# A change to a kernel

A Trainium2 kernel in Tile. Each change is traced through the code before it is run; then its result is given, and at the end why.

## The inputs

From the reference program:

~~~python
kernel_name = 'mk_gnn_preln_d1_gnn_r8_06bf6d'
_drawn_inputs = setup_inputs
def setup_inputs(seed: int=0):
    np.random.seed(seed)
    _w = jnp.asarray
    def _rec_inputs():
        import jax
        import jax.numpy as jnp
        _gk = jax.random.key(seed)
        x = -0.0003713 + 1 * jax.random.normal(jax.random.fold_in(_gk, 1), (12500, 256), jnp.float32)
        _s = jax.random.randint(jax.random.fold_in(_gk, 2), (100000,), 0, 12500, jnp.int32)
        _d = jax.random.randint(jax.random.fold_in(_gk, 3), (100000,), 0, 12500, jnp.int32)
        _loop = jnp.arange(12500, dtype=jnp.int32)
        src = jnp.concatenate([_s, _d, _loop])
        dst = jnp.concatenate([_d, _s, _loop])
        _o = jnp.argsort(dst, stable=True)
        src = src[_o]
        dst = dst[_o]
        edge_type_8 = jax.random.randint(jax.random.fold_in(_gk, 12), (212500,), 0, 8, jnp.int32)
        return (x, src, dst, edge_type_8)
    x, src, dst, edge_type_8 = _rec_inputs()
    def _L0_gnn_setup():
        import jax, jax.numpy as jnp
        import numpy as np
        N_NODES = 6250
        N_EDGES = 100000
        IN_FEAT = 256
        OUT_FEAT = 256
        NUM_RELS = 8
        ALPHA = 0.5
        key = jax.random.key(seed)
        k1, k2, k3, k4, k5, k6 = jax.random.split(key, 6)
        x = jax.random.normal(k1, (N_NODES, IN_FEAT), dtype=jnp.float32)
        edge_index = jax.random.randint(k2, (2, N_EDGES), 0, N_NODES, dtype=jnp.int64)
        edge_type = jax.random.randint(k3, (N_EDGES,), 0, NUM_RELS, dtype=jnp.int64)
        gain = float(np.sqrt(2.0))
        lim_w = gain * float(np.sqrt(6.0 / (IN_FEAT + OUT_FEAT)))
        weight = jax.random.uniform(k4, (NUM_RELS, IN_FEAT, OUT_FEAT), dtype=jnp.float32, minval=-lim_w, maxval=lim_w)
        loop_weight = jax.random.uniform(k5, (IN_FEAT, OUT_FEAT), dtype=jnp.float32, minval=-lim_w, maxval=lim_w)
        h_bias = jnp.zeros((OUT_FEAT,), dtype=jnp.float32)
        return {'edge_index': edge_index, 'x': x, 'edge_type': edge_type, 'weight': weight, 'h_bias': h_bias, 'loop_weight': loop_weight}
    _L0_gnn_all = _L0_gnn_setup()
    _L0_gnn_in = {k: v for k, v in _L0_gnn_all.items() if k in ('weight', 'h_bias', 'loop_weight')}
    del _L0_gnn_all
    return {'x': x, 'src': src, 'dst': dst, 'edge_type_8': edge_type_8, 'L0_gnn_weight': _L0_gnn_in['weight'], 'L0_gnn_h_bias': _L0_gnn_in['h_bias'], 'L0_gnn_loop_weight': _L0_gnn_in['loop_weight']}
def setup_inputs(seed=0):
    import zlib
    import numpy as np
    out = dict(_drawn_inputs(seed))
    spreads = {'L0_gnn_h_bias': (0.0, 0.31)}
    factors = {}
    for name, (base, spread) in spreads.items():
        noise = np.random.default_rng([zlib.crc32(name.encode()), seed]).standard_normal(out[name].shape)
        drawn = base * np.exp(spread * noise) if base else spread * noise
        out[name] = jnp.asarray(drawn.astype(out[name].dtype))
    for name, factor in factors.items():
        out[name] = (out[name] * factor).astype(out[name].dtype)
    return out
~~~

## The kernel

This version passes the check below. Parts that the changes do not touch are left out, as marked.

~~~python
import dataclasses
from contextlib import ExitStack
import concourse.bass as bass
import concourse.tile as tile
from concourse import mybir
from concourse.masks import make_identity, make_lower_triangular
from concourse._compat import with_exitstack
F32 = mybir.dt.float32
BF16 = mybir.dt.bfloat16
U8 = mybir.dt.uint8
I32 = mybir.dt.int32
AF = mybir.ActivationFunctionType
ALU = mybir.AluOpType
AX = mybir.AxisListType
PSUM = bass.MemoryType.PSUM
DRAM = bass.MemoryType.DRAM
SYNC_DEP = mybir.DependencyInfo(mybir.DependencyClass.Sync, mybir.DependencyReason.DATA)
DVE = mybir.EngineType.DVE
SP = mybir.EngineType.SP
ACT = mybir.EngineType.Activation
P = 128
EPS = 1e-5
ALPHA = 0.5
# ... lines 24 to 30 stand in the diff
SHIFT = 6
LASTS = 22
PLACES = 32
TURNS = 256
NEAR = 8
WIN = 22
REACH = ((0, 13), (5, 17))
GROUP = 128
SLOTS = 6
CLEARED = 3
RING = GROUP * SLOTS
MSGS = 66
AHEAD = 64
STARTED = 24
STEEP = 2
NARROW = 170
SLOPE = 5
NEXT = 24
CLOSE = 8
SINGLE = 28
FETCH = 4
SOURCES = 32
BY_SP = (0, 2)
HOLD = 8
FAR = 36
COUNTERS = 4
LANDINGS = 68
QUAD = 4
LEAD = 4
PAIR = 2
LAG = 1
BANKS = 4
DELAY = 6
REST = 3
SOON = 8
BATCH = 4
SHARED = 3
ROWS = 6
FIRST = 4
LATE = 8
PREP = 232
LOADED = 20
EARLY = 44
SETTLE = 4
ROOM = 5
SHARE = 1.15
OVERDUE = 24
REGS = 16
class Plan:
    def __init__(self, N, E):
        U = PAIR * P
        first = RAW * U
        self.NU = NU = -(-E // U) if E <= first else RAW + -(-(E - first) // EDGES)
        self.EU = E - (NU - 1) * U if E <= first else E - first - (NU - RAW - 1) * EDGES
        self.NB = NB = 1 + -(-max(0, NU - RAW) // P)
        self.NT = NU * PAIR - (1 if self.EU <= P else 0)
        self.rate = N / E * EDGES
        s = 6.5 * (E / 4) ** 0.5 + EDGES
        lines = [(U, 0), (EDGES, first - RAW * EDGES)]
        last = (1.05 * EDGES, 1.05 * (first - RAW * EDGES) - 0.05 * E - 0.8 * EDGES + s)
        self.low = [(a * N / E, (b - s) * N / E) for a, b in [*lines, last]]
        self.high = [(a * N / E, (b + s) * N / E) for a, b in lines]
        self.starts = list(range(0, N, GROUP))
        self.ends = self.starts[1:] + [N]
        self.NG = len(self.starts)
        self.last = [
            min([NU - 1, *(int((e + 2 - b) / a) + 1 for a, b in self.low)]) for e in self.ends]
        self.last[-1] = NU - 1
        self.first = [
            max(0, min(int((s - WIN - 2 - b) / a) for a, b in self.high) - 1) if s else 0
            for s in self.starts]
        self.blocks = [
            [k for k in range(1, NB)
             if max(a * (RAW + P * (k - 1)) + b for a, b in self.low) <= e + NEAR
             and max(a * min(NU - 1, RAW + P * k - 1) + b for a, b in self.high) + WIN + LASTS + 2 >= s]
            for s, e in zip(self.starts[::XG], self.starts[XG::XG] + [N])]
        self.typed = min([q for q, b in enumerate(self.blocks) if b], default=len(self.blocks))
        assert XG * self.typed >= SLOTS
def general_path(tc, x, src, dst, etype, bias, out, h32, w, wl, ident):
    nc = tc.nc
    N, D = x.shape
    E = src.shape[0]
    KC = D // P
    R = w.shape[2] // D
    with tc.tile_pool(name="gd", bufs=1, space=DRAM) as gd, \
# ... lines 116 to 120 left out
        before = gc.tile([P, P], F32, name="before")
        make_lower_triangular(nc, before, val=1.0, diag=False)
# ... lines 123 to 156 left out
        def edges(e0, n):
# ... lines 158 to 179 left out
            nc.vector.scalar_tensor_tensor(
                of[:n], c["s"][:n], float(R), c["t"][:n], op0=ALU.mult, op1=ALU.add)
# ... lines 182 to 189 left out
            nc.gpsimd.indirect_dma_start(
                out=acc[:, :], out_offset=bass.IndirectOffsetOnAxis(ap=to[:n, 0:1], axis=0),
                in_=ss[:n], in_offset=None, compute_op=ALU.add)
# ... lines 193 to 211 left out
):
    nc = tc.nc
    N, D = x.shape
    E = src.shape[0]
    R = weight.shape[0]
    KC = D // P
    C = R * WIN
    narrow = R * max(n for _, n in REACH)
    assert all(o + n <= WIN for o, n in REACH)
    assert KC * R * WIN <= 512
    plan = Plan(N, E)
    NT = plan.NT
    U = PAIR * P
    NU = plan.NU
    EU = plan.EU
    NB = plan.NB
    TB, SB = (R - 1).bit_length(), SHIFT
    assert R == 1 << TB and N << (TB + SB) < 1 << 24
    assert RAW <= P and RAW % REGS == 0 and WIDE - U < 1 << SB and SPAN < N and P % TURN == 0 and BEFORE + EDGES < WIDE
    scale = ALPHA**0.5
    loop_scale = (1.0 - ALPHA) ** 0.5
    dram = ctx.enter_context(tc.tile_pool(name="dram", bufs=1, space=DRAM))
    h32 = dram.tile([N, D], F32, name="h32")
    h32_bytes = h32.bitcast(U8).rearrange("n d -> (n d)").unsqueeze(0)
    const = ctx.enter_context(tc.tile_pool(name="const", bufs=1))
    ident = const.tile([P, P], F32, name="ident")
    eps = const.tile([P, 1], F32, name="eps")
    ones = const.tile([P, 1], F32, name="ones")
    w = const.tile([P, KC, R * D], F32, name="w")
    wl = const.tile([P, KC, D], F32, name="wl")
    low = const.tile([P, NB], F32, name="low")
    high = const.tile([P, NB], F32, name="high")
    counts = const.tile([P, NB], F32, name="counts")
    line = const.tile([P, XG * GROUP], F32, name="line")
    ones_b = const.tile([P, P], BF16, name="ones_b")
    zero = const.tile([P, 1], F32, name="zero")
    unused = const.tile([P, D], F32, name="unused")
    steps = const.tile([P, 1], F32, name="steps")
    most = const.tile([P, 1], F32, name="most")
    limit = const.tile([P, 1], F32, name="limit")
    flag = const.tile([1, 1], I32, name="flag")
    NK = -(-N // RING)
    wraps = const.tile([P, NK], F32, name="wraps")
    def row_of(u):
        return (0, u) if u < RAW else (1 + (u - RAW) // P, (u - RAW) % P)
    def place_of(t):
        u, i = divmod(t, PAIR)
        half = 0 if PAIR * u + 1 == NT else PAIR - 1 - i
        b, row = row_of(u)
        return b, half, row
    with ExitStack() as main:
        ring = main.enter_context(tc.tile_pool(name="ringp", bufs=1))
        acc = ring.tile([P, KC, R, RING + 2 * WIN], F32, name="acc")
        ep = main.enter_context(tc.tile_pool(name="ep", bufs=1))
        rowp = main.enter_context(tc.tile_pool(name="rowp", bufs=ROWS))
        idx = main.enter_context(tc.tile_pool(name="idx", bufs=2))
        cols = main.enter_context(tc.tile_pool(name="cols", bufs=2))
        small = main.enter_context(tc.tile_pool(name="small", bufs=4))
        msgs = main.enter_context(tc.tile_pool(name="msgs", bufs=MSGS // PAIR))
        ohs = main.enter_context(tc.tile_pool(name="ohs", bufs=2 + LEAD // QUAD))
        early = main.enter_context(tc.tile_pool(name="early", bufs=1))
        marks = main.enter_context(tc.tile_pool(name="marks", bufs=1))
        selves = main.enter_context(tc.tile_pool(name="selves", bufs=SLOTS + 1))
        types = main.enter_context(tc.tile_pool(name="types", bufs=2))
        ps_e = main.enter_context(tc.tile_pool(name="ps_e", bufs=1, space=PSUM))
        banks = [ps_e.tile([P, 512], F32, name=f"ps{i}") for i in range(BANKS)]
        ps_c = main.enter_context(tc.tile_pool(name="ps_c", bufs=1, space=PSUM))
        fixed = ps_c.tile([P, 512], F32, name="fixed")
        iota_f = fixed[:, :C]
        packed = fixed[:, C : C + WIDE].bitcast(I32)
        assert C + WIDE <= 512
        ps_d = main.enter_context(tc.tile_pool(name="ps_d", bufs=1, space=PSUM))
        pt = ps_d.tile([P, 512], F32, name="pt")
        ps_o = main.enter_context(tc.tile_pool(name="ps_o", bufs=1, space=PSUM))
        outs = [ps_o.tile([P, 2, D], F32, name=f"po{i}") for i in range(2)]
        msg, oh, offsets, kind = {}, {}, {}, {}
        firsts, stops, loops, marked, typed, gidx, col = {}, {}, {}, {}, {}, {}, {}
        added, zeroed = {}, {}
        single, fetches = {}, {SP: [], ACT: []}
        counters = [tc.alloc_semaphore(f"rows{i}") for i in range(COUNTERS)]
        fetched, summed = {}, {}
        landings = [tc.alloc_semaphore(f"landed{i}") for i in range(LANDINGS)]
        landed = {}
        state = {"h32": None}
        runs = {}
        def in_run(kind, i, last):
            name, count = runs.get(kind, (None, 0))
            key = f"{kind}{count}"
            if last:
                if name is not None:
                    tc.declare_fence(i.ins, group=key)
                runs[kind] = (None, count + 1)
            else:
                tc.no_tile_sem_insts.add(i.ins.name)
                tc.add_to_no_dep_group(key, i.ins)
                runs[kind] = (key, count)
            return i
        def load_indices(b):
            nat = {name: ep.tile([P, WIDE + 1], I32, name=f"nat_{name}") for name in "std"}
            if b == 0:
                for name, a in (("s", src), ("d", dst), ("t", etype)):
                    nc.sync.dma_start(nat[name][:, :U], bass.AP(
                        tensor=a.tensor, offset=a.offset, ap=[[U, P], [1, U]]))
                return nat
            rows_ = min(P, NU - RAW - (b - 1) * P)
            first = RAW * U + (b - 1) * P * EDGES
            begins = [first + r * EDGES - BEFORE for r in range(rows_)]
            full = sum(e + WIDE + 1 <= E for e in begins)
            spans = [first + k * SPAN for k in range(-(-rows_ // TURN))]
            nat["spans"] = small.tile([P, 2], I32, name="spans")
            if b == NB - 1:
                for name in "std":
                    nc.vector.memset(nat[name], N if name == "d" else 0)
                nc.vector.memset(nat["spans"][:, 0:1], 0)
                nc.vector.memset(nat["spans"][:, 1:2], N + SPAN - (E - spans[-1]))
            for name, a, more in (("s", src, 0), ("d", dst, 1), ("t", etype, 0)):
                if full:
                    nc.sync.dma_start(nat[name][:full, : WIDE + more], bass.AP(
                        tensor=a.tensor, offset=a.offset + begins[0],
                        ap=[[EDGES, full], [1, WIDE + more]]))
                for r in range(full, rows_):
                    n = min(WIDE + more, E - begins[r])
                    nc.sync.dma_start(
                        nat[name][r : r + 1, :n],
                        a[begins[r] : begins[r] + n].rearrange("(p q) -> p q", p=1))
            queue = nc.scalar if b > 1 else nc.sync
            for k, e in enumerate(spans):
                n = min(TURN, rows_ - k * TURN)
                both = 2 if e + SPAN < E else 1
                queue.dma_start(nat["spans"][k * TURN : k * TURN + n, :both], bass.AP(
                    tensor=dst.tensor, offset=dst.offset + e, ap=[[0, n], [SPAN, both]]))
            return nat
        def turned(got, cols, to):
            def turn():
                for i in range(PAIR):
                    half = slice(i * P, (i + 1) * P)
                    in_run("turns", nc.tensor.transpose(
                        pt[:, half], got[cols][:, half], ident), i == PAIR - 1)
            return [lambda: shared(
                turn, [(2, lambda: nc.vector.tensor_copy(to(), pt[:, :U]))], wait=SETTLE)]
        def work_tile(got, name, tag, dtype=F32):
            got[name] = ep.tile(
                [P, U if tag == 3 else WIDE], dtype, tag=f"work{tag}", name=name)
            return got[name]
        def core(got, name):
            return got[name][:, BEFORE : BEFORE + EDGES]
        def kept_sources(b, got):
            def keep():
                single[b] = idx.tile([P, P], I32, name="single")
                nc.vector.tensor_single_scalar(
# ... lines 362 to 371 left out
        def sources(b, got):
# ... lines 373 to 380 left out
            def spans():
                got["from_"] = small.tile([P, 1], F32, name="from_")
                nc.vector.tensor_tensor(got["from_"], got["spans"][:, 0:1], steps, op=ALU.add)
# ... lines 384 to 386 left out
                nc.vector.tensor_scalar(
                    got["kept"], got["kept"], most, limit if b == NB - 1 else float(U),
                    op0=ALU.add, op1=ALU.min)
            def stays():
                nc.vector.tensor_scalar(
                    work_tile(got, "stay", 1), got["rise"], 0.0, None, op0=ALU.is_equal)
                firsts[b] = small.tile([P, 1], F32, name="firsts")
                nc.vector.tensor_copy(firsts[b], got["d"][:, BEFORE : BEFORE + 1])
            def shifts():
                nc.vector.scalar_tensor_tensor(
                    work_tile(got, "code", 2), got["d"][:, :WIDE], got["from_"], got["stay"],
                    op0=ALU.subtract, op1=ALU.mult)
            def codes():
                nc.vector.scalar_tensor_tensor(
                    got["code"], got["code"], float(R), got["t"][:, :WIDE], op0=ALU.mult, op1=ALU.add)
            def packs():
                nc.vector.scalar_tensor_tensor(
                    packed, got["s"][:, :WIDE], float(1 << (TB + SB)), got["code"],
                    op0=ALU.mult, op1=ALU.add)
            def unpacks():
                nc.vector.tensor_single_scalar(
                    work_tile(got, "from", 5, I32)[:, :U], packed[:, :U], TB + SB,
                    op=ALU.logical_shift_right)
                nc.vector.tensor_scalar(
                    work_tile(got, "sf", 2)[:, :U], got["from"][:, :U], 0.0, float(N - 1),
                    op0=ALU.max, op1=ALU.min)
                nc.vector.tensor_single_scalar(
                    work_tile(got, "rest", 3, I32)[:, :U], packed[:, :U], (1 << (TB + SB)) - 1,
                    op=ALU.bitwise_and)
            return [rises, spans, stays, shifts, codes, packs, *compacted(got, TB, SB, WIDE), unpacks,
                    *turned(got, "sf", lambda: gidx.setdefault(b, idx.tile([P, U], I32, name="gidx"))),
                    *kept_sources(b, got)]
        def last_edges(b, got):
            if b == 0:
                return []
            def selves_():
                nc.vector.tensor_tensor(
                    work_tile(got, "same", 5)[:, :EDGES], core(got, "s"), core(got, "d"),
                    op=ALU.is_equal)
            def ends():
                nc.vector.scalar_tensor_tensor(
                    work_tile(got, "end", 2)[:, :EDGES], core(got, "rise"), 1.0, got["same"][:, :EDGES],
                    op0=ALU.is_equal, op1=ALU.mult)
            def moves():
                nc.vector.scalar_tensor_tensor(
                    core(got, "rise"), core(got, "d"), firsts[b], line[:, :EDGES],
                    op0=ALU.subtract, op1=ALU.subtract)
            def codes():
                nc.vector.scalar_tensor_tensor(
                    core(got, "rise"), core(got, "rise"), -2.0 * R, core(got, "t"),
                    op0=ALU.mult, op1=ALU.add)
            def packs():
                nc.vector.scalar_tensor_tensor(
                    packed[:, :EDGES], core(got, "rise"), 1.0, got["end"][:, :EDGES],
                    op0=ALU.add, op1=ALU.mult)
            def number():
                got["ends"] = small.tile([P, 1], F32, name="number")
                nc.vector.tensor_reduce(got["ends"], got["end"][:, :EDGES], AX.X, ALU.add)
                stops[b] = small.tile([P, 1], F32, name="ends")
                nc.vector.tensor_tensor(stops[b], firsts[b], got["ends"], op=ALU.add)
            def kept():
                nc.vector.tensor_single_scalar(
                    work_tile(got, "kinds", 5, I32)[:, :LASTS], packed[:, :LASTS], 2 * R - 1,
                    op=ALU.bitwise_and)
                loops[b] = small.tile([P, 2, PLACES + LASTS], BF16, name="loops")
                nc.vector.memset(loops[b][:, 0, LASTS:PLACES], 0.0)
                nc.vector.scalar_tensor_tensor(
                    loops[b][:, 0, :LASTS], line[:, :LASTS], got["ends"], got["kinds"][:, :LASTS],
                    op0=ALU.is_lt, op1=ALU.mult)
            def begins():
                at = small.tile([P, LASTS], I32, name="at")
                nc.vector.tensor_scalar(at, line[:, :LASTS], firsts[b], None, op0=ALU.add)
                nc.vector.tensor_single_scalar(at, at, TURNS - 1, op=ALU.bitwise_and)
                nc.vector.tensor_copy(loops[b][:, 0, PLACES:], at)
                nc.vector.tensor_scalar(
                    loops[b][:, 1, :], loops[b][:, 0, :], -1.0, None, op0=ALU.mult)
            return [selves_, ends, moves, codes, packs, number,
                    *compacted(got, TB + 1, (EDGES - 1).bit_length(), EDGES), kept, begins]
        def columns(b, got):
            halves = [(slice(i * P, (i + 1) * P), o, n)
                      for i, (o, n) in enumerate(REACH if b < NB - 1 else ((0, WIN), (0, WIN)))]
            def bases():
                if b == 0:
                    got["first"] = got["d"][:, 0:1]
                else:
                    up = small.tile([P, 1], I32, name="up")
                    nc.vector.tensor_single_scalar(
                        up, got["rest"][:, 0:1], TB, op=ALU.logical_shift_right)
                    got["first"] = small.tile([P, 1], F32, name="first")
                    nc.vector.tensor_tensor(got["first"], up, got["from_"], op=ALU.add)
                got["base"] = small.tile([P, 1], F32, name="base")
                nc.vector.tensor_scalar(
                    got["base"], got["first"], low[:, b : b + 1], high[:, b : b + 1],
                    op0=ALU.max, op1=ALU.min)
            def plain():
                nc.vector.tensor_scalar(
                    work_tile(got, "col", 2)[:, :U], got["d"][:, :U], got["base"], None,
                    op0=ALU.subtract)
            def plain_from():
                work_tile(got, "there", 1)
                for h, o, _ in halves:
                    nc.vector.tensor_scalar(
                        got["there"][:, h], got["col"][:, h], float(o), None, op0=ALU.is_ge)
            def plain_to():
                for h, o, n in halves:
                    nc.vector.scalar_tensor_tensor(
                        got["there"][:, h], got["col"][:, h], float(o + n), got["there"][:, h],
                        op0=ALU.is_lt, op1=ALU.mult)
            def plain_typed():
                nc.vector.scalar_tensor_tensor(
                    got["col"][:, :U], got["col"][:, :U], float(R), got["t"][:, :U],
                    op0=ALU.mult, op1=ALU.add)
            def plain_final():
                for h, o, _ in halves:
                    nc.vector.scalar_tensor_tensor(
                        got["col"][:, h], got["col"][:, h], float(1 - R * o), got["there"][:, h],
                        op0=ALU.add, op1=ALU.mult)
            def plain_sum():
                nc.vector.memset(counts[:, b : b + 1], 0.0)
                nc.vector.tensor_reduce(
                    counts[:RAW, b : b + 1], got["there"][:RAW, :U], AX.X, ALU.add)
            def offs():
                off = small.tile([P, 1], F32, name="off")
                nc.vector.tensor_tensor(off, got["from_"], got["base"], op=ALU.subtract)
                got["add"] = small.tile([P, PAIR], F32, name="add")
                for i, (_, o, _) in enumerate(halves):
                    nc.vector.tensor_scalar(
                        got["add"][:, i : i + 1], off, float(R), float(1 - R * o),
                        op0=ALU.mult, op1=ALU.add)
            def fits():
                fit = got["fit"] = small.tile([P, 1], F32, name="fit")
                nc.vector.tensor_reduce(fit, core(got, "stay"), AX.X, ALU.add)
                nc.vector.tensor_scalar(
                    fit, fit, got["ends"], float(EDGES), op0=ALU.add, op1=ALU.is_equal)
                far = small.tile([P, 4], F32, name="far")
                nc.vector.tensor_tensor(far[:, 0:1], got["first"], got["base"], op=ALU.subtract)
                nc.vector.tensor_tensor(far[:, 1:2], firsts[b], got["base"], op=ALU.subtract)
                nc.vector.tensor_scalar(
                    far[:, 2:4], got["d"][:, 0 : WIDE : WIDE - 1], got["from_"], None,
                    op0=ALU.subtract)
                for i, least, greatest in (
                        (0, 0, WIN), (1, -NEAR, WIN), (2, 0, WIDE - U), (3, 0, WIDE - U)):
                    nc.vector.scalar_tensor_tensor(
                        fit, far[:, i : i + 1], float(least), fit, op0=ALU.is_ge, op1=ALU.mult)
                    nc.vector.scalar_tensor_tensor(
                        fit, far[:, i : i + 1], float(greatest), fit, op0=ALU.is_le, op1=ALU.mult)
            def there():
                nc.vector.tensor_scalar(
                    work_tile(got, "there", 1)[:, :U], line[:, :U], got["kept"], None, op0=ALU.is_lt)
            def moved():
                work_tile(got, "col", 2)
                for i, (h, _, _) in enumerate(halves):
                    nc.vector.tensor_scalar(
                        got["col"][:, h], got["rest"][:, h], got["add"][:, i : i + 1], 0.0,
                        op0=ALU.add, op1=ALU.max)
# ... lines 542 to 552 left out
            def sum_():
                got["valid"] = small.tile([P, 1], F32, name="valid")
                nc.vector.tensor_reduce(got["valid"], got["there"][:, :U], AX.X, ALU.add)
            def all_():
                nc.vector.scalar_tensor_tensor(
                    got["valid"], got["ends"], float(LASTS), got["valid"], op0=ALU.min, op1=ALU.add)
# ... lines 559 to 566 left out
        def places(b, got):
# ... lines 568 to 571 left out
            def turns():
                got["turns"] = small.tile([P, 1], F32, name="turns")
                nc.vector.tensor_reduce(got["turns"], got["wrapped"], AX.X, ALU.add)
            def position():
                got["pos"] = small.tile([P, 1], F32, name="pos")
                nc.vector.scalar_tensor_tensor(
                    got["pos"], got["turns"], float(-RING), got["base"][:, 0:1],
                    op0=ALU.mult, op1=ALU.add)
# ... lines 580 to 585 left out
        def verdict(got):
            def count():
                got["count"] = small.tile([P, 1], F32, name="count")
                nc.vector.tensor_reduce(got["count"], counts, AX.X, ALU.add)
# ... lines 590 to 623 left out
        def step():
            while held():
# ... lines 626 to 629 left out
        def held():
            return any(j[-1] for j in active) or any(j[-1] for j in jobs)
# ... lines 632 to 637 left out
        for d in range(0, N, XG * P):
            k = min(XG, (N - d) // P)
            pieces += [(d, k, P)] if k else []
            if (N - d) // P < XG and (N - d) % P:
# ... lines 642 to 671 left out
        def close():
# ... lines 673 to 680 left out
            nc.vector.tensor_tensor(both[:, :k, :], halves[:, :, 0, :], halves[:, :, 1, :], op=ALU.add)
# ... lines 682 to 686 left out
            nc.vector.tensor_tensor(spread[:, :k], spread[:, :k], both[:, :k, 2], op=ALU.add)
# ... lines 688 to 702 left out
        def load_rows(i):
            if i < len(pieces):
                _, k, n = pieces[i]
                xts[i] = rowp.tile([P, XG, D], F32, tag="rows", name="xt")
# ... lines 707 to 730 left out
        def gather(t):
# ... lines 732 to 747 left out
            if kind[t] == "h":
                n = landed[t] = len(landed)
                i.then_inc(landings[n % LANDINGS], 16)
                tc.no_tile_sem_insts.add(i.ins.name)
# ... lines 752 to 759 left out
        def load_sources(t, r0, engine):
# ... lines 761 to 767 left out
            def fetch_row(i, v):
# ... lines 769 to 771 left out
                tc.no_tile_sem_insts.add(j.ins.name)
# ... lines 773 to 808 left out
        def edge_sums(t):
# ... lines 810 to 818 left out
            free = added.get(t // PAIR - BANKS)
# ... lines 820 to 825 left out
                j = nc.tensor.wait_ge(counters[k % COUNTERS], 16 * P * (k // COUNTERS + 1))
                tc.declare_fence(j.ins, group=f"rows{t}")
            for c in range(KC):
                j = nc.tensor.matmul(
                    ps[:, c, first : first + width], m[:, c * P : (c + 1) * P], o[:, :width],
                    start=(i == 0 and c == 0), stop=(end and c == KC - 1), skip_group_check=True)
                if t in landed and c == 0:
                    n = landed[t]
                    j.wait_op(landings[n % LANDINGS], 16 * (n // LANDINGS + 1), "sem-ge")
                    tc.declare_no_dep(
                        j.ins, group=f"landed{t}", reason="waits for the landing by count")
                    tc.declare_fence(j.ins, group=f"landed{t}")
                else:
                    in_run("sums", j, end and c == KC - 1)
            latest["pe"] = j.ins
            if end:
                latest["unit"] = j.ins.name
            if t in fetched:
                summed[fetched[t]] = j.ins.name
            return ps
        sums = {}
        latest, made = {"pe": None}, {}
        order = RING + WIN
        def add_sums(u, ps):
            empty = []
            for g in range(1, plan.NG):
                if plan.first[g] == u:
                    while plan.first[g] and (g, "slot") not in zeroed:
                        advance(None)
                    empty += [zeroed.pop(k) for k in [k for k in zeroed if k[0] == g]]
            a = acc[:, :, :, bass.ds(offsets.pop(u), WIN)]
            a = dataclasses.replace(a, dep_tracking_offset=order)
            ps = ps.rearrange("p c (d r) -> p c r d", r=R)
            i = nc.vector.tensor_tensor(a, a, ps, op=ALU.add)
            added[u] = i.ins
            for j in empty:
                tc.add_manual_dep(i.ins, j.name, SYNC_DEP, reason="columns are empty")
        def clear(g):
            s0 = g % SLOTS * GROUP
            a = acc[:, :, :, s0 : s0 + GROUP].rearrange("p c r d -> p (c r) d")
            i = nc.scalar.activation(a, zero.unsqueeze(2).to_broadcast([P, KC * R, GROUP]), AF.Copy)
            zeroed[g, "slot"] = i.ins
        def turn_nodes(g, pool):
            n = plan.ends[g] - plan.starts[g]
            pst = pt[:, : KC * P].rearrange("p (c d) -> p c d", c=KC)
            def turn():
                rows_ = got["h", g // XG][:, g % XG, :]
                for c in range(KC):
                    in_run("turns", nc.tensor.transpose(
                        pst[:, c, :n], rows_[:n, c * P : (c + 1) * P], ident[:n, :n]), c == KC - 1)
            def keep():
                got["self", g] = pool.tile([P, KC, GROUP], F32, name="self_t")
                nc.vector.tensor_copy(got["self", g][:, :, :n], pst[:, :, :n])
            return turn, keep, pst
        def begin(g):
            n = plan.ends[g] - plan.starts[g]
            q, k = divmod(g, XG)
            turn, keep, pst = turn_nodes(g, selves)
            s0 = g % SLOTS * GROUP
            def own(r):
                of = typed[q][:, k * GROUP : k * GROUP + n].unsqueeze(1).to_broadcast([P, KC, n])
                i = nc.vector.scalar_tensor_tensor(
                    acc[:, :, r, s0 : s0 + n], of, float(r + 1), pst[:, :, :n],
                    op0=ALU.is_equal, op1=ALU.mult)
                in_run("own", i, r == R - 1)
                if r == R - 1:
                    zeroed[g, "slot"] = i.ins
            def write():
                for r in range(R):
                    writes.append((g, 0.42, lambda r=r: own(r)))
            shared(turn, [(2, write), (2, keep)], lambda: q in typed)
        def mark(q):
            while any(b not in loops for b in plan.blocks[q]):
                step()
            marked[q] = []
            for k, b in enumerate(plan.blocks[q]):
                m = marks.tile([P, 2, XG * GROUP], BF16, tag=f"mark{k}", name="mark")
                for i, edge in enumerate((firsts[b], stops[b])):
                    in_run("marks", nc.vector.tensor_scalar(
                        m[:, i, :], line, edge, float(-plan.starts[XG * q]),
                        op0=ALU.subtract, op1=ALU.is_ge), b == plan.blocks[q][-1] and i == 1)
                marked[q].append((b, m))
        def find_types(q):
            def find():
                parts = [(b, m, i) for b, m in marked.pop(q) for i in range(2)]
                for b, m, i in parts:
                    in_run("types", nc.tensor.matmul(
                        pt[: PLACES + LASTS], loops[b][:, i, :], m[:, i, :],
                        start=(b, m, i) == parts[0], stop=(b, m, i) == parts[-1]),
                        (b, m, i) == parts[-1])
            def kinds_of():
                of = marks.tile([P, 2, XG * GROUP], BF16, tag="mark0", name="of")
                nc.vector.tensor_tensor(
                    of[:LASTS, 0, :].rearrange("p (h n) -> p h n", n=TURNS),
                    pt[PLACES : PLACES + LASTS, :].rearrange("p (h n) -> p h n", n=TURNS),
                    line[PLACES : PLACES + LASTS, :TURNS].unsqueeze(1).to_broadcast(
                        [LASTS, XG * GROUP // TURNS, TURNS]), op=ALU.is_equal)
                nc.vector.tensor_tensor(
                    of[:LASTS, 1, :], of[:LASTS, 0, :], pt[:LASTS, :], op=ALU.mult)
                marked[q] = of[:LASTS, 1, :]
            shared(find, [(2, kinds_of)])
            def spread():
                nc.tensor.matmul(pt, ones_b[:LASTS], marked.pop(q), start=True, stop=True)
            def types_of():
                typed[q] = types.tile([P, XG * GROUP], BF16, name="types")
                nc.vector.tensor_copy(typed[q], pt)
            shared(spread, [(1, types_of)], lambda: q in marked, wait=SETTLE)
        got = {}
        def load_groups(name, table, q):
            if XG * q >= plan.NG:
                return
            d0, d1 = plan.starts[XG * q], plan.ends[min(plan.NG, XG * (q + 1)) - 1]
            full, rest = divmod(d1 - d0, P)
            rows_ = got[name, q] = rowp.tile([P, XG, D], F32, tag="rows", name=f"{name}r")
            if full:
                nc.sync.dma_start(
                    rows_[:, :full, :],
                    table[d0 : d0 + full * P].rearrange("(k p) d -> p k d", p=P))
            if rest:
                nc.sync.dma_start(rows_[:rest, full, :], table[d0 + full * P : d1])
        def group_ahead(g):
            q, k = divmod(g, XG)
            def load(q):
                load_groups("x", x, q)
                if q < plan.typed:
                    load_groups("h", h32, q)
            work = []
            if g == 0:
                work.append((0.0, lambda: load(0)))
            if q < plan.typed:
                def turned_nodes():
                    turn, keep, _ = turn_nodes(g, early)
                    shared(turn, [(2, keep)])
                work.append((0.4, turned_nodes))
            if k == XG - 2:
                work.append((0.0, lambda: load(q + 1)))
            return work
        def wrap(g):
            i = nc.vector.tensor_add(
                acc[:, :, :, 0:WIN], acc[:, :, :, 0:WIN], acc[:, :, :, RING : RING + WIN])
            tc.add_manual_dep(i.ins, added[plan.last[g]].name, SYNC_DEP, reason="sums complete")
            nc.vector.memset(acc[:, :, :, RING : RING + WIN], 0.0)
        def group_work(g):
            d0, n = plan.starts[g], plan.ends[g] - plan.starts[g]
            s0 = g % SLOTS * GROUP
            first_dep = [True]
            def product(r, c):
                if (r, c) == (R, 0):
                    got["out", g] = outs[g % 2][:, 0, :]
                if r == R:
                    while ("self", g) not in got:
                        advance(None)
                    lhs, rhs = got["self", g][:, c, :n], wl[:, c, :]
                else:
                    lhs, rhs = acc[:, c, r, s0 : s0 + n], w[:, c, r * D : (r + 1) * D]
                i = nc.tensor.matmul(got["out", g][:n], lhs, rhs, start=(r == R and c == 0),
                                     stop=(r == R - 1 and c == KC - 1))
                latest["pe"] = in_run(
                    "loops" if r == R else "products", i, r >= R - 1 and c == KC - 1).ins
                if (r, c) == (R, 0) and g < 2:
                    tc.add_manual_dep(i.ins, done["bias"], SYNC_DEP, reason="one engine at a time")
                if r < R and first_dep[0]:
                    first_dep[0] = False
                    tc.add_manual_dep(i.ins, added[plan.last[g]].name, SYNC_DEP, reason="sums complete")
            def finish():
                q, k = divmod(g, XG)
                rows_ = got["x", q]
                nc.vector.tensor_add(rows_[:n, k, :], rows_[:n, k, :], outs[g % 2][:n, 1, :])
                nc.vector.tensor_add(rows_[:n, k, :], rows_[:n, k, :], got["out", g][:n])
                if XG * (q + 1) >= plan.NG:
                    nc.sync.dma_start(out[d0 : d0 + n], rows_[:n, k, :])
                elif k == XG - 1:
                    first = plan.starts[XG * q]
                    nc.sync.dma_start(
                        out[first : d0 + n].rearrange("(k p) d -> p k d", p=P), rows_)
                b = g + SLOTS
                q, k = divmod(b, XG)
                if b < plan.NG:
                    if q < plan.typed:
                        clear(b)
# ... lines 1006 to 1012 stand in the diff
                    if k == XG - 1:
                        find_types(q + 1)
            def last():
                done["late"].append((done["tile"] + REST, finish))
            work = []
            for r in [R, *range(R)]:
                for c in range(KC):
                    work.append((0.55, lambda r=r, c=c: product(r, c)))
            work.append((0.0, last))
            return work
        with tc.manual_schedule():
            load = prepare(0)
            load[0]()
            for i in range(ROWS - 2):
                load_rows(i)
            make_identity(nc, ident)
            iota_i = marks.tile([P, XG * GROUP], I32, tag="mark0", name="iota_i")
            nc.gpsimd.iota(iota_i, pattern=[[1, XG * GROUP]], base=0, channel_multiplier=0)
            tid = small.tile([P, NB], I32, name="tid")
            nc.gpsimd.iota(tid[:, 0:1], pattern=[[0, 1]], base=0, channel_multiplier=1)
            nc.gpsimd.iota(tid[:, 1:], pattern=[[P, NB - 1]], base=RAW, channel_multiplier=1)
            for k in range(NK):
                nc.gpsimd.memset(wraps[:, k : k + 1], (k + 1) * RING - 0.5)
            nc.vector.memset(eps, EPS)
            nc.vector.memset(ones, 1.0)
            nc.vector.memset(ones_b, 1.0)
            nc.vector.memset(zero, 0.0)
            head = len(sources(0, {}))
            for f in load[1 : 1 + head]:
                f()
            for t in range(min(STARTED, NT)):
                gather(t)
            gathered = min(STARTED, NT)
            for bound, lines in ((low, plan.low), (high, plan.high)):
                whole = small.tile([P, NB], I32, name="whole")
                f = small.tile([P, NB], F32, name="bound_f")
                nc.vector.tensor_scalar(f, tid, *lines[0], op0=ALU.mult, op1=ALU.add)
                for a, b in lines[1:]:
                    other = small.tile([P, NB], F32, name="bound_o")
                    nc.vector.tensor_scalar(other, tid, a, b, op0=ALU.mult, op1=ALU.add)
                    nc.vector.tensor_max(f, f, other)
                nc.vector.tensor_scalar(
                    whole, f, 0.0, float(max(0, N - WIN)), op0=ALU.max, op1=ALU.min)
                nc.vector.tensor_copy(bound, whole)
            turn = small.tile([P, 1], I32, name="turn")
            nc.vector.tensor_single_scalar(turn, tid[:, 0:1], TURN - 1, op=ALU.bitwise_and)
            for column, a, b in ((steps, EDGES - U, -BEFORE), (most, -U, SPAN)):
                nc.vector.tensor_scalar(
                    column, turn, float(a), float(b), op0=ALU.mult, op1=ALU.add)
            nc.vector.tensor_scalar(
                limit, tid[:, 0:1], float(row_of(NU - 1)[1]), float(-P if NT % PAIR else 0),
                op0=ALU.is_equal, op1=ALU.mult)
            nc.vector.tensor_scalar(limit, limit, float(U), None, op0=ALU.add)
            nc.vector.tensor_copy(line, iota_i)
            nc.vector.tensor_copy(iota_f, line[:, 1 : C + 1])
            for f in load[1 + head :]:
                f()
            nc.vector.memset(acc[:, :, :, RING:].rearrange("p c r d -> p (c r) d"), 0.0)
            for g in range(min(CLEARED, plan.NG)):
                clear(g)
            background += [(4 * (g - CLEARED), lambda g=g: clear(g))
                           for g in range(CLEARED, min(SLOTS, plan.NG))]
            def load_weights():
                bias_in = got["bias"] = rowp.tile([P, XG, D], F32, tag="rows", name="biasr")[:, 0, :]
                nc.sync.dma_start(
                    bias_in, bass.AP(tensor=bias.tensor, offset=bias.offset, ap=[[0, P], [1, D]]))
                for c in range(KC):
                    nc.sync.dma_start(
                        w[:, c, :].rearrange("p (r o) -> p r o", r=R),
# ... lines 1082 to 1096 left out
            def blocks_ahead(t):
                for b in range(1, NB):
                    if t == max(0, PAIR * (RAW + P * (b - 1)) - PREP):
# ... lines 1100 to 1131 left out
            for t in range(0, 2 * BATCH, BATCH):
                after += batch(t)
                while len(after) > 1:
# ... lines 1135 to 1137 left out
            for t in range(NT):
# ... lines 1139 to 1141 left out
                while gathered < min(NT, goal(t)):
# ... lines 1143 to 1178 left out
                while late and late[0][0] <= t:
# ... lines 1180 to 1182 left out
                while writes and credit > 0:
# ... lines 1184 to 1190 left out
                while (background and background[0][0] <= t and not held()
# ... lines 1192 to 1198 left out
                while queue and (budget > 0 and t >= queue[0][0] or t >= queue[0][1]):
# ... lines 1200 to 1204 left out
                while waiting and (len(waiting) > LAG or t == NT - 1):
                    u, ps = waiting.pop(0)
                    add_sums(u, ps)
                    while (next_group < plan.NG and plan.last[next_group] <= u
                           and (done["weights"] or (NT <= 400 and done["norm"] == len(pieces)))):
                        g = next_group
                        while background and NT <= 400:
                            step()
                        until = PAIR * (plan.first[g + SLOTS] - 3) - REST if g + SLOTS < plan.NG else NT - 1
                        ready = t + max(0, min(DELAY, NT - 1 - t - 2 * DELAY))
                        if g >= plan.NG - SOON:
                            ready = min(ready, t + 1)
                        until = max(ready, min(until, ready + int(GROUP / plan.rate * PAIR)))
                        if g >= plan.NG - SOON:
                            until = min(until, ready + DELAY)
                        if g and g % SLOTS == 0:
# ... lines 1221 to 1223 left out
                        if g + 1 < plan.NG:
# ... lines 1225 to 1228 left out
            while background:
                step()
            while held():
                advance(None)
            state["general"] = nc.values_load(flag[0:1, 0:1], min_val=0, max_val=1)
            while queue or late:
# ... lines 1235 to 1259 left out
~~~

## The check

Each version is built for the chip and then run in the instruction-level simulator with its race detector on. The run must end, and the outputs must be finite and agree with the reference within bounds. A version can fail by a data race, a semaphore race, a deadlock, NaN or inf, wrong values, a read of memory that it has not written, or a refusal by the build. The simulator fills memory that was never written with NaN and refuses most reads of bytes that still belong to an earlier tile. Tile gives a tile its slot at its first write; tiles of one tag take their slots in the order in which the code first writes them, while other ready work may be reordered; a deadlock over slots is found when the kernel is built.

## Change 1, to the kernel above

~~~diff
--- before.py
+++ after.py
@@ -24,7 +24,7 @@
 XG = 4
 EDGES = 271
 TURN = 16
-RAW = 112
+RAW = 80
 SPAN = TURN * EDGES
 BEFORE = 6
 WIDE = 312
@@ -1006,7 +1006,7 @@
                     else:
                         begin(b)
                 if q + 1 >= plan.typed and XG * (q + 1) < plan.NG:
-                    if k == XG // 4:
+                    if k == max(XG // 4, SLOTS - XG * q):
                         load_groups("h", h32, q + 1)
                     if k == XG - 2:
                         mark(q + 1)
~~~

### Trace

1. The diff, hunk by hunk.
- Hunk 1: `RAW` goes from 112 to 80. It touches `NU`, `EU`, `NB`, `NT`, `plan.low/high/first/last/blocks/typed`, `row_of`, the `tid` iota, the block loads, and the tags `mark{k}`, `types` and `rows`.
- Hunk 2: in `finish`, the load of `got["h", q + 1]` (tag `rows`) moves from `k == 1` to `k == max(1, 6 - 4q)`, with `q, k = divmod(g + SLOTS, XG)`.

2. Sizes. U = 256, first = 20480. (212500 − 20480)/271 = 708.56, so NU = 789. EU = 192020 − 708·271 = 152 > 128, so NT = 1578. NB = 1 + ⌈709/128⌉ = 7. The old values were NU = 791, EU = 90, NT = 1581 (odd), NB = 7. Shapes over NB keep their size. `RAW <= P and RAW % REGS == 0` holds at 80.

3. Last block, b = 6: rows_ = 709 − 640 = 69, first = 193920. Row 68 begins at 212342, leaving 158 elements: 6 of overlap and 152 edges. The per-row loop loads it with `n = min(WIDE + more, E - begins[r])`. The last span is 193920 + 4·4336 = 211264, and adding SPAN passes E, so `both = 1`. The memset at `b == NB - 1` supplies column 1. `limit` becomes 256 on every row, with `d` padded by N. Block 0 still loads 128·256 indices, in range.

4. Does `assert XG * self.typed >= SLOTS` hold? s = 6.5·230.49 + 271 = 1769.2 and N/E = 1/17. The second line is (271, 20480 − 21680 = −1200). For block 1 at u = 80, low = (20480 − 1769.2)/17 = 1100.6. The third line gives 22764 − 1260 − 10625 − 217 = 10662, lower. Test `<= e + NEAR`: e = 512 gives 520, no; e = 1024 gives 1032, no; e = 1536 gives 1544, yes. So typed = 2 and 8 ≥ 6 holds. With RAW = 112, low = 1582 > 1544, so typed was 3.

5. Hunk 2 by hand. b starts at 6.
- b = 6: q = 1, k = 2. b = 7: q = 1, k = 3. Now q + 1 = 2 ≥ typed.
- The old test `k == 1` is never met for q = 1. The new one gives max(1, 2) = 2, so `finish` of g = 0 loads h quad 2, then calls `mark(2)` at `k == XG - 2`.
- `finish` of g = 1 calls `find_types(2)`.
- `finish` of g = 2 has b = 8, q = 2, not below typed, so `begin(8)` reads `got["h", 2]`, written two finishes earlier.
- For q ≥ 2, max(1, negative) = 1, as before. The last quad, 24, is loaded at b = 93, and `24·4 < 98` holds.
Every quad from 2 to 24 has a writer before its `begin`.

6. Has `h32` been written when quad 2 (rows 1024 to 1535) is read? Groups start only under `done["weights"]`, since NT > 400. `group_ahead(0)` already reads `h32` before that `finish`, and `table[d0 : ...]` is a static slice of a pool tile, which Tile tracks. The normalising writes stand in left-out lines.

7. Slots of tag `rows`, six buffers. At `finish(0)` the tiles are x0, h0 and new h2; the bias tile's readers are left out. `load(1)` adds x1 and h1 at g = 2, and `finish(3)` adds h3 at b = 9. h0 is last read by the turn for g = 3, x0 by the store in `finish(3)`, h2 by `begin(11)` in `finish(5)`. The peak is x0, h0, h2, x1, h1, h3 = 6 if h0 is still held. Later x2 comes at g = 6, without an h load as 2 is not below typed; by then x0 and h0 have had their last readers. The count fits ROWS.

8. Is `loops[1]` ready for `mark(2)`? last[0] is about int((130 + 104)/15.06) + 1 = 16, so g = 0 finishes after tile 32. Block 1 is prepared at `max(0, 2·80 − 232) = 0`; it was also 0 before (224 − 232). `while any(b not in loops ...): step()` forces the work in any case. `begin` waits on `q in typed`, and `add_sums` loops until `(g, "slot")` is in `zeroed`, then adds a Sync dependency on it.

9. Do typed groups cover block 1's nodes? Its self edges start at node ≥ about 1100 − NEAR, in quad 2 by the `low` bound. Nodes 1024 up to there come from raw units, whose sums add onto the slot. The marks `line - edge >= -start` are zero below `firsts`, so the type is 0 there and `own` writes zeros, since it matches only `r + 1`.

10. Weighing. The asserts hold, the new typed value of 2 is matched by hunk 2, and the tail block is padded. The riskiest new access is `begin(8)` reading `got["h", 2]`, closed by `if k == max(XG // 4, SLOTS - XG * q)`. The residual risk is a slot deadlock on `rows` at its full count, dependent on left-out scheduling lines. The forecast is a pass.

Verdict before the run: it passes the check (chance of passing: 80 in 100).

### Result

The version read memory that it had not written, or went out of bounds.

~~~text
RuntimeError: Attempt to read data for sbuf tensor loops_1829 (id: 314) accessed memory that's partially uninitialized
~~~

## Trying a fix

The message names a `loops` tile read while only part of it was written. `kept()` enters the new tile in `loops[b]` but writes only plane 0, columns 0 to 31. The separate job `begins()` writes columns 32 to 53 and all of plane 1. `mark` steps only `while any(b not in loops ...)`, so it can stop between the two, and `find_types` then reads both planes, 54 columns each. `RAW = 80` makes `typed` 2, so `mark(2)` now comes in `finish(0)` and `find_types(2)` in `finish(1)`, while block 1 still starts at tile 0; it likely catches block 1 between those jobs. A repair can make membership in `loops` mean a fully written tile. Publishing at the end of `begins()` covers every block and keeps both hunks; the other printed tables show no such split.

~~~diff
--- before.py
+++ after.py
@@ -449,8 +449,8 @@
                     work_tile(got, "kinds", 5, I32)[:, :LASTS], packed[:, :LASTS], 2 * R - 1,
                     op=ALU.bitwise_and)
-                loops[b] = small.tile([P, 2, PLACES + LASTS], BF16, name="loops")
-                nc.vector.memset(loops[b][:, 0, LASTS:PLACES], 0.0)
+                got["loops"] = small.tile([P, 2, PLACES + LASTS], BF16, name="loops")
+                nc.vector.memset(got["loops"][:, 0, LASTS:PLACES], 0.0)
                 nc.vector.scalar_tensor_tensor(
-                    loops[b][:, 0, :LASTS], line[:, :LASTS], got["ends"], got["kinds"][:, :LASTS],
+                    got["loops"][:, 0, :LASTS], line[:, :LASTS], got["ends"], got["kinds"][:, :LASTS],
                     op0=ALU.is_lt, op1=ALU.mult)
             def begins():
@@ -458,7 +458,8 @@
                 nc.vector.tensor_scalar(at, line[:, :LASTS], firsts[b], None, op0=ALU.add)
                 nc.vector.tensor_single_scalar(at, at, TURNS - 1, op=ALU.bitwise_and)
-                nc.vector.tensor_copy(loops[b][:, 0, PLACES:], at)
+                nc.vector.tensor_copy(got["loops"][:, 0, PLACES:], at)
                 nc.vector.tensor_scalar(
-                    loops[b][:, 1, :], loops[b][:, 0, :], -1.0, None, op0=ALU.mult)
+                    got["loops"][:, 1, :], got["loops"][:, 0, :], -1.0, None, op0=ALU.mult)
+                loops[b] = got["loops"]
             return [selves_, ends, moves, codes, packs, number,
                     *compacted(got, TB + 1, (EDGES - 1).bit_length(), EDGES), kept, begins]
~~~

`mark` now steps until `begins()` has written the last plane, so every matmul of `find_types` follows all writes of its `loops` tile in program order. Tile count, shape and tag are unchanged, and no new space is taken. The wait can pull one more background job forward, which is harmless. The remaining risk lies in what the first fault hid: the `rows` slots with quad 2 loaded early, or the reuse of tag `mark0` when the first groups finish close together. A pass is more likely than not. Chance of passing: 77 in 100.

The patched version passed the check.

The run confirms that publishing the tile after its last write closes the fault and that both hunks pass with it; the patched version was not run on a chip. The patch cures the order. It gives up little: `mark` may trace `begins()` earlier. That block 1 was the one caught rests on left-out pacing, as "likely" says. Waiting in `mark` on a separate flag set at the end of `begins` would also serve.

## Why change 1 failed

The rule comes from the code: every write whose bytes a reader needs must be traced before that reader. Before the change only timing protected these lines, under the same guard: with typed at 3, the first `mark` came at b = 10 (g = 4), four finishes later than now. A chip would be harmed too (not run): the matmul would take stale SBUF bytes, and `typed[q]` is computed from its result.

The trace in hindsight. Step 8 asked the right question and closed it wrongly: "`while any(b not in loops ...): step()` forces the work in any case." It assumed that presence in the dictionary means a fully written tile. It also noted that block 1 is prepared at tile 0 in both versions, but did not set that against the earlier first `mark`, which follows from steps 4 and 5. Step 10 therefore named the wrong riskiest access; it was the read of `loops[b][:, i, :]` in `find`. The counts in steps 2 to 5 hold on recount. The `rows` risk named in step 10 did not arise: the patched version built without a deadlock and passed.

To carry over. When a change moves a consumer earlier, or its writer later, in a hand-scheduled trace, check that the readiness guard (`b in loops`) becomes true only after the last step that writes what the consumer reads, not at the step that allocates the tile.
